# A change to a kernel

A Trainium2 kernel in raw Bass. Each change is traced through the code before it is run; then its result is given, and at the end why.

## The kernel

This version passes the check below. Parts that the changes do not touch are left out, as marked.

~~~python
from contextlib import ExitStack
import concourse.bass as bass
from concourse import mybir
F32 = mybir.dt.float32
F32R = mybir.dt.float32r
BF16 = mybir.dt.bfloat16
F16 = mybir.dt.float16
I32 = mybir.dt.int32
ALU = mybir.AluOpType
ACT = mybir.ActivationFunctionType
X = mybir.AxisListType.X
P = 128
BANK = 512
START = 1
# ... lines 15 to 17 left out
class Chain:
    def __init__(self, eng, sem, done=0, turn=None, per=0):
        self.eng, self.sem, self.done, self.turn, self.per, self.n = eng, sem, done, turn, per, 0
    def mark(self, ins):
        ins.then_inc(self.sem, 1)
        self.n += 1
        return ins
    def value(self):
        return self.done + self.n if self.turn is None else self.turn * self.per + (self.done + self.n)
    def wait(self):
        self.eng.wait_ge(self.sem, self.value())
    def link(self, ins):
        self.mark(ins)
        self.wait()
    def close(self):
        assert self.turn is None or self.n == self.per, (self.n, self.per)
        return self.n
def build(nc, I, out):
    B, C, IH, IW = I["x"].shape
    TXT = I["txt"].shape[1]
    D = C
    IMG = IH * IW
    N = IMG + TXT
    TPB = -(-N // P)
    LAST = N - (TPB - 1) * P
    NPAD = TPB * P
    T = B * TPB
    NCH = T * P // BANK
    TPC = BANK // P
    TAPS = 9
    G5 = 5
    PW = IW + 2
    PAIRS = [(0, 1), (3, 4), (6, 7), (2, 5), (8, None)]
    ROWS = 8
    CT = ROWS * IW
    HALF = CT // 2
    CPB = IH // ROWS
    E0, _, F = I["L0_ffn_w1"].shape
    E1 = I["L1_ffn_W1"].shape[0]
    HEADS = 8
    DH = D // HEADS
    assert T * P % BANK == 0 and F == P and D == 64
    def off(tap):
        return (tap // 3) * PW + tap % 3
    cols, at = {}, 0
    for name, n in (("tok_w2", G5 * P), ("a0_q", P), ("a0_k", P), ("a0_v", P), ("a0_o", P), ("f0_g", P),
                    ("f0_w1", E0 * P), ("a1_q", P), ("a1_k", P), ("a1_v", P), ("f1_g", P),
                    ("f1_w1", E1 * P)):
        cols[name] = at
        at += n
    WCOLS = at
    rows, at = {}, 0
    for name, n in (("f0_b1", E0), ("f1_b1", E1), ("tok_b1", 1), ("tok_b3", 1), ("a0_bq", 1), ("a0_bk", 1),
                    ("a0_bv", 1), ("a0_bo", 1), ("f0_gb", 1), ("f1_gb", 1), ("tok_b2", G5), ("f0_b2", E0 // 2),
# ... lines 72 to 75 left out
    with ExitStack() as ctx:
        def sb(name, shape, dt=F32, stack=ctx):
            return stack.enter_context(nc.sbuf_tensor(name, shape, dt))
        def sem(name):
            return ctx.enter_context(nc.semaphore(name))
        bank = [ctx.enter_context(nc.psum_tensor(f"bank{i}", [P, BANK], F32)) for i in range(8)]
        H = sb("H", [P, T, D])
        WS = sb("WS", [P, WCOLS], F32R)
        tok_w1 = sb("tok_w1", [P, G5, D])
        tok_w3 = sb("tok_w3", [P, G5, D])
# ... lines 86 to 94 left out
        E_PER = I["L0_attn_edge_index"].shape[1] // P
        edges_f = sb("edges_f", [P, 2, E_PER])
# ... lines 97 to 100 left out
        stored = sem("stored")
        ln_dve = sem("ln_dve")
        ln_centred = sem("ln_centred")
        ln_squared = sem("ln_squared")
        ln_var = sem("ln_var")
        ln_std = sem("ln_std")
        def W(name, i=0, n=P):
            return WS[:, cols[name] + i * P:cols[name] + i * P + n]
        def bcol(name, i=0, lo=0, hi=P):
            return bias[lo:hi, rows[name] + i:rows[name] + i + 1]
        LOADS = [0]
# ... lines 112 to 117 stand in the diff
        tok_w2_raw = sb("tok_w2_raw", [P, D * TAPS], F32, ctx_w)
        brow = sb("brow", [P, P], F32, ctx_w)
        wt = sb("wt", [D, 3, P], F32, ctx_w)
        edges = sb("edges", [P, 2, E_PER], I32, ctx_w)
        negative = sb("negative", [P, 2, E_PER], F32, ctx_w)
        e_max = sb("e_max", [P, 1], F32, ctx_w)
        e_top = sb("e_top", [1, 2], F32, ctx_w)
        HOTS = 4
        hot = sb("hot", [P, HOTS, 2, BANK], BF16, ctx_w)
        w_zeroed = sem("w_zeroed")
        edges_loaded = sem("edges_loaded")
        w_loaded = sem("w_loaded")
        edges_cast = sem("edges_cast")
        w_sorted = sem("w_sorted")
        w_rounded = sem("w_rounded")
        ident_set = sem("ident_set")
        tables_turned = sem("tables_turned")
        tables_copied = sem("tables_copied")
        hot_ready = sem("hot_ready")
        hot_used = sem("hot_used")
        counts_zeroed = sem("counts_zeroed")
# ... lines 139 to 144 stand in the diff
                LOADS[0] += 1
            e.dma_start(edges[:, :, :], I["L0_attn_edge_index"].rearrange("a (p j) -> p a j", p=P)).then_inc(edges_loaded, 16)
            load(gb[:, 0, :], I["L0_attn_gamma"].partition_broadcast(P))
            load(gb[:, 1, :], I["L0_attn_beta"].partition_broadcast(P))
            load(gb[:, 2, :], I["L0_ffn_gamma"].partition_broadcast(P))
            load(gb[:, 3, :], I["L0_ffn_beta"].partition_broadcast(P))
            load(row_bias[:, 0, :], I["L0_attn_bv"].partition_broadcast(P))
            load(row_bias[:, 1, :], I["L0_attn_bo"].partition_broadcast(P))
            load(f0_w2[:, :, :], I["L0_ffn_w2"].rearrange("e f n -> f e n"))
            load(f1_w2[:, :, :], I["L1_ffn_W2"].rearrange("e f n -> f e n"))
# ... lines 155 to 161 stand in the diff
                     I["L0_ffn_w1"].rearrange("e k m -> k e m"))
                load(half[:, cols["f1_w1"]:cols["f1_w1"] + E1 * P].rearrange("k (e m) -> k e m", e=E1),
                     I["L1_ffn_W1"].rearrange("e k m -> k e m"))
                load(half[:, cols["f0_g"]:cols["f0_g"] + E0], I["L0_ffn_gate_w"])
                load(half[:, cols["f1_g"]:cols["f1_g"] + E1], I["L1_ffn_gate_w"])
                for name in "qkvo":
                    for m in (0, D):
                        c = cols["a0_" + name] + m
                        load(half[:, c:c + D], I["L0_attn_W" + name])
                load(tok_w2_raw[lo:lo + D, :], I["L0_tok_W2"])
            for name, src, n in (("f0_b2", "L0_ffn_b2", E0), ("f1_b2", "L1_ffn_b2", E1)):
                load(brow[rows[name]:rows[name] + n // 2, :], I[src].rearrange("(p a) d -> p (a d)", a=2))
            w1_taps = I["L0_tok_W1"].rearrange("(c t) n -> t c n", t=TAPS)
            w3_taps = I["L0_tok_W3"].rearrange("(c t) n -> t c n", t=TAPS)
            b2_taps = I["L0_tok_b2"].rearrange("(o c t) -> t o c", t=TAPS, o=1)
            for g, pair in enumerate(PAIRS):
                for h, tap in enumerate(pair):
                    if tap is not None:
                        load(tok_w1[h * D:(h + 1) * D, g, :], w1_taps[tap])
                        load(tok_w3[h * D:(h + 1) * D, g, :], w3_taps[tap])
                        r = rows["tok_b2"] + g
                        load(brow[r:r + 1, h * D:(h + 1) * D], b2_taps[tap], allow_slow_non_contiguous=True)
            load(brow[rows["f0_b1"]:rows["f0_b1"] + E0, :], I["L0_ffn_b1"])
            load(brow[rows["f1_b1"]:rows["f1_b1"] + E1, :], I["L1_ffn_b1"])
            for name, src in (("tok_b1", "L0_tok_b1"), ("tok_b3", "L0_tok_b3"), ("a0_bq", "L0_attn_bq"),
                              ("a0_bk", "L0_attn_bk"), ("a0_bv", "L0_attn_bv"), ("a0_bo", "L0_attn_bo")):
                for m in (0, D):
                    load(brow[rows[name]:rows[name] + 1, m:m + D], I[src].rearrange("(o n) -> o n", o=1))
            load(brow[rows["f0_gb"]:rows["f0_gb"] + 1, 0:E0], I["L0_ffn_gate_b"].rearrange("(o n) -> o n", o=1))
# ... lines 191 to 196 stand in the diff
                   allow_small_or_imprecise_dtypes=True).then_inc(ident_set, 1)
# ... lines 198 to 211 stand in the diff
            for k in range(2):
                e.wait_ge(sel_set, k + 1)
                e.affine_select(out=sel_f[:, :, :], in_=sel_f[:, :, :], compare_op=ALU.not_equal, fill=1.0,
                                base=-32 * k, pattern=[[-1, max(E0, E1)], [0, D]],
                                channel_multiplier=1).then_inc(sel_set, 1)
            e.memset(head_rows[:, :], 0.0).then_inc(heads_set, 1)
            for k, r in enumerate(range(2 * DH)):
                e.wait_ge(heads_set, k + 1)
# ... lines 220 to 231 stand in the diff
            e.wait_ge(tables_turned, 1)
            e.activation(bias[:, :], bank[4][:, 0:NBIAS], ACT.Copy).then_inc(tables_copied, 1)
        def weights_vector(e):
            for t in range(TPC):
                e.memset(bank[t][:, :], 0.0).then_inc(counts_zeroed, 1)
            e.wait_ge(edges_loaded, 16)
            ids = Chain(e, edges_cast)
            ids.link(e.tensor_copy(edges_f[:, :, :], edges[:, :, :]))
            ids.link(e.tensor_scalar(negative[:, :, :], edges_f[:, :, :], 0.0, float(N), ALU.is_lt, ALU.mult))
            ids.link(e.tensor_tensor(edges_f[:, :, :], edges_f[:, :, :], negative[:, :, :], ALU.add))
            ids.link(e.tensor_reduce(e_max[:, :], edges_f[:, :, :].rearrange("p a j -> p (a j)"), X, ALU.max))
            e.wait_ge(ident_set, 1)
            with e.Fori(0, E_PER // HOTS) as i:
                for u in range(HOTS):
                    e.wait_ge(hot_used, i * HOTS + (u + 1))
                    for a in range(2):
                        e.tensor_scalar(hot[:, u, a, :], node[:, :],
                                        edges_f[:, a, bass.ds(i * HOTS + u, 1)], None,
                                        ALU.is_equal).then_inc(hot_ready, 1)
            for t in range(TPC):
# ... lines 252 to 274 stand in the diff
            top.link(e.tensor_copy(any_far[:, :], e_top[:, 1:2]))
# ... lines 276 to 288 stand in the diff
            for i in range(3):
                last = e.transpose(bank[5][:, i * D:(i + 1) * D], wt[:, i, :], ident[0:D, 0:D])
# ... lines 291 to 300 stand in the diff
        h1_lo = [sb(f"h1_lo{b}", [P, CT], F32R, ctx_t) for b in range(2)]
        NG = 3
# ... lines 303 to 315 stand in the diff
        t_halves = sem("t_halves")
        t_logit = sem("t_logit")
        t_gate = sem("t_gate")
        t_gated = sem("t_gated")
        t_out = sem("t_out")
        t_stored = sem("t_stored")
# ... lines 322 to 348 stand in the diff
            with e.Fori(0, TURNS) as i:
                def at(n, per=1):
                    return i * (UC * per) + n
                def first_product(c):
                    u, j = divmod(c, CPB)
                    if j == 0:
                        e.wait_ge(img_copied[u], i * 48 + 48)
                    e.wait_ge(t_relu, at(c + 1))
                    for g in range(G5):
                        for h in range(2):
                            mm = e.matmul(bank[c % 2][h * D:(h + 1) * D, 0:HALF], tok_w1[:, g, :],
                                          taps(g, u, j, h * ROWS // 2, (h + 1) * ROWS // 2),
                                          start=(g == 0), stop=(g == G5 - 1))
                    mm.then_inc(t_h, 1)
                def gate_logits(c):
                    if c == 0:
                        e.wait_ge(t_inH, i * (UB * TGROUPS) + 2)
                    e.wait_ge(t_split, at(c + 1) + START)
                    for g in range(G5):
                        k = c * G5 + g
                        b = bank[2 + k % 4]
                        e.wait_ge(t_gate, i * (UC * G5) + (k + 1))
                        e.matmul(b[:, 0:CT], W("tok_w2", g), h1_hi[c % 2][:, :], start=True, stop=False)
                        e.matmul(b[:, 0:CT], W("tok_w2", g), h1_lo[c % 2][:, :], start=False, stop=True).then_inc(t_logit, 1)
                def last_product(c):
                    e.wait_ge(t_gated, i * (UC * G5) + (c + 1) * G5 + START)
                    e.wait_ge(t_stored, at(c + 1))
                    for g in range(G5):
                        for h in range(2):
                            mm = e.matmul(bank[6 + c % 2][h * D:(h + 1) * D, 0:HALF], tok_w3[:, g, :],
                                          gated[c % 2][:, g, h * HALF:(h + 1) * HALF],
                                          start=(g == 0), stop=(g == G5 - 1))
# ... lines 381 to 389 left out
                for u in range(UB):
                    for k in range(0, TPB, TPC):
                        r = u * TGROUPS + k // TPC
                        if r == 0:
                            e.wait_ge(t_stored, at(UC + 2))
                            e.wait_ge(t_gate, i * (UC * G5) + (UC * G5 + 4))
                        e.wait_ge(t_inH, i * (UB * TGROUPS) + (r + 1))
# ... lines 397 to 400 left out
        def tok_scalar(e):
            e.sem_inc(t_relu, 2)
            e.sem_inc(t_gate, 4)
            with e.Fori(0, TURNS) as i:
                for c in range(UC + 1):
# ... lines 406 to 414 left out
                    if c >= 1:
                        for g in range(G5):
                            k = (c - 1) * G5 + g
                            e.wait_ge(t_logit, i * (UC * G5) + (k + 1 + START))
                            e.wait_ge(t_gated, i * (UC * G5) + max(k + 1 - NG, 0) + START)
                            e.activation(gate[k % NG][:, :], bank[2 + k % 4][:, 0:CT], ACT.Sigmoid,
                                         bias=bcol("tok_b2", g)).then_inc(t_gate, 1)
        def tok_vector(e):
            e.sem_inc(t_stored, 2)
            e.sem_inc(t_inH, 2)
            e.wait_ge(img_zeroed, 3 * UB)
            with e.Fori(0, TURNS) as i:
                def split(c):
                    e.wait_ge(t_relu, i * UC + (c + 3))
                    e.wait_ge(t_logit, i * (UC * G5) + max(c - 1, 0) * G5 + START)
# ... lines 430 to 432 left out
                    e.tensor_tensor(h1_lo[c % 2][:, :], h1[c % 2][:, :], hi[:, :].bitcast(F32),
                                    ALU.subtract).then_inc(t_split, 1)
                def store(c):
                    u, j = divmod(c, CPB)
                    e.wait_ge(t_out, i * UC + (c + 1 + START))
                    if j == 0:
                        e.wait_ge(t_turned, i * (UB * TGROUPS) + START)
# ... lines 440 to 445 left out
                for c in range(UC):
                    u, j = divmod(c, CPB)
# ... lines 448 to 450 left out
                    for g in range(G5):
                        e.wait_ge(t_gate, i * (UC * G5) + (c * G5 + g + 1 + 4))
                        e.tensor_tensor(gated[c % 2][:, g, :].rearrange("p (h w) -> p h w", w=IW),
                                        gate[(c * G5 + g) % NG][:, :].rearrange("p (h w) -> p h w", w=IW),
                                        taps(g, u, j), ALU.mult).then_inc(t_gated, 1)
                    if c >= 1:
                        store(c - 1)
                store(UC - 1)
                for u in range(UB):
                    for k in range(0, TPB, TPC):
                        r = u * TGROUPS + k // TPC
                        e.wait_ge(t_turned, i * (UB * TGROUPS) + (r + 1 + START))
                        whole = k + TPC < TPB
                        n, hi = (TPC, P) if whole else (1, IMG % P)
                        e.tensor_copy(H[0:hi, bass.ds(i * (UB * TPB) + (u * TPB + k), n), :],
# ... lines 466 to 471 stand in the diff
        NORMS = 4
        LN_LINKS = B + 1 + B + 1
        def rows_of(t, b):
            return t[:, b * TPB:(b + 1) * TPB, :]
        def over_d(t2, b):
            return t2[:, b * TPB:(b + 1) * TPB].unsqueeze(2).broadcast_to([P, TPB, D])
        def over_t(v):
            return v.unsqueeze(1).broadcast_to([P, TPB, D])
        def norm_vector(e, k, src, affine=None):
            ch = Chain(e, ln_dve, k * LN_LINKS)
# ... lines 482 to 485 left out
            for b in range(B):
                e.tensor_tensor(rows_of(Y, b), rows_of(src, b), over_d(stat[:, 1, :], b),
                                ALU.subtract).then_inc(ln_centred, 1)
# ... lines 489 to 497 left out
            if affine is not None:
# ... lines 499 to 501 left out
                for b in range(B):
                    e.wait_ge(ln_gamma, (affine // 2) * B + b + 1)
                    e.wait_ge(ln_beta, (affine // 2) * B + b + 1)
                    e.tensor_tensor(rows_of(H, b), rows_of(H, b), rows_of(Y, b), ALU.add).then_inc(ln_gamma_in, 1)
# ... lines 506 to 513 left out
        def norm_gpsimd(e, affine):
            for b in range(B):
                e.tensor_tensor(rows_of(H, b), rows_of(H, b), over_t(gb[:, affine + 1, :]), ALU.add).then_inc(ln_beta, 1)
# ... lines 517 to 521 left out
        ctx_n = ExitStack()
# ... lines 523 to 525 left out
        ctx_n.close()
# ... lines 527 to 535 left out
        def double_chunk(e, tr, done, k, tokens, n):
            e.wait_ge(tr["turned"], turned_by(tr, done, max(k + 1 - DUPS, 0)))
            e.activation(tr["dup"][k % DUPS][:, 0:n, :, :], tokens.unsqueeze(2).broadcast_to([P, n, 2, D]),
                         ACT.Copy).then_inc(tr["doubled"], 1)
# ... lines 540 to 547 left out
        def high_chunk(e, tr, done, k, n, hi):
            e.wait_ge(tr["turned"], turned_by(tr, done, k + 1))
            e.activation(hi, tr["banks"][k % len(tr["banks"])][:, 0:n * P], ACT.Copy).then_inc(tr["high"], 1)
        def low_chunk(e, tr, done, k, n, hi, lo):
            e.wait_ge(tr["high"], turned_by(tr, done, k + 1))
            e.tensor_tensor(lo, tr["banks"][k % len(tr["banks"])][:, 0:n * P], hi.bitcast(F32),
                            ALU.subtract).then_inc(tr["low"], 1)
# ... lines 555 to 562 left out
        def ffn(name, E, w2, kind, into, k, C0, N0, P0, L0, norms):
            st = ExitStack()
# ... lines 565 to 569 left out
            LG = sb(f"{name}_LG", [P, T, E], F32, st)
            WH = sb(f"{name}_WH", [P, T, E], F32R, st)
            keep = ExitStack()
# ... lines 573 to 575 left out
            keep.close()
            keep = ExitStack()
# ... lines 578 to 583 left out
            keep.close()
# ... lines 585 to 600 left out
            st.close()
# ... lines 602 to 604 left out
            def a_tensor(e):
                with e.Fori(0, TURNS_A) as i:
# ... lines 607 to 622 left out
            def a_scalar(e):
                with e.Fori(0, TURNS_A) as i:
# ... lines 625 to 635 left out
            def a_vector(e):
                with e.Fori(0, TURNS_A) as i:
# ... lines 638 to 651 left out
            def b_vector(e):
                ch = Chain(e, g_dve, L0)
                L, top, pos, ex = LG[:, :, :], red[:, 0, :], red[:, 1, :], red[:, 2, :]
                places = place[:, :].unsqueeze(1).broadcast_to([P, T, E])
                e.wait_ge(place_set, k + 1)
                if kind == "gelu":
                    ch.link(e.tensor_reduce(top, L, X, ALU.max))
                    e.tensor_tensor(L, L, over_e(top), ALU.subtract).then_inc(g_exp, 1)
                    e.wait_ge(g_act, k + 1)
                    ch.link(e.tensor_reduce(top, L, X, ALU.add))
                    ch.link(e.reciprocal(top, top))
                    ch.link(e.tensor_tensor(L, L, over_e(top), ALU.mult))
                def best(oh, values, top):
                    ch.link(e.tensor_reduce(top, values, X, ALU.max))
                    ch.link(e.tensor_tensor(oh, values, over_e(top), ALU.is_equal))
# ... lines 667 to 669 left out
                first, second, rest = oh1[:, :, :], oh2[:, :, :], oh3[:, :, :]
                best(first, L, top)
                ch.link(e.scalar_tensor_tensor(out=rest, in0=first, scalar=MASKED, in1=L, op0=ALU.mult, op1=ALU.add))
                best(second, rest, red[:, 3, :])
                if kind == "gelu":
                    ch.link(e.tensor_tensor(first, first, second, ALU.add))
                    ch.link(e.tensor_tensor(L, L, first, ALU.mult))
                else:
                    e.tensor_tensor(ex, red[:, 3, :], top, ALU.subtract).then_inc(g_exp, 1)
# ... lines 679 to 682 left out
                    ch.link(e.tensor_tensor(first, first, over_e(red[:, 4, :]), ALU.mult))
                    ch.link(e.tensor_tensor(second, second, over_e(red[:, 5, :]), ALU.mult))
                    ch.link(e.tensor_tensor(L, first, second, ALU.add))
                ch.link(e.tensor_copy(WH[:, :, :], L))
                ch.link(e.tensor_tensor(L, L, WH[:, :, :].bitcast(F32), ALU.subtract))
                assert ch.close() == GATE_LINKS, ch.n
# ... lines 689 to 692 left out
            def loop_chunks(e, body):
                body(0, 0, 0, False)
                body(1, 1, 1, False)
                with e.Fori(0, (NCH - 3) // 2) as i:
# ... lines 697 to 700 left out
            def c_gpsimd(e):
# ... lines 702 to 712 left out
                def beta(c):
                    h = tiles(H, c)
                    e.tensor_tensor(h, h, gb[:, 3, :].unsqueeze(1).broadcast_to([P, TPC, D]), ALU.add).then_inc(G["n_beta"], 1)
                widen(0, 0, True)
                def body(c, par, past, last):
                    if not last:
# ... lines 719 to 726 left out
            def c_tensor(e):
# ... lines 728 to 753 left out
                def output(c, x):
# ... lines 755 to 759 left out
                    e.matmul(y[(x % 2) * D:(x % 2 + 1) * D, :], w2[:, x, :], hid[x % RING][:, :],
                             start=True, stop=True, skip_group_check=True).then_inc(used, 1)
# ... lines 762 to 772 left out
                def body(c, par, past, last):
                    for x in range(E):
                        if x == min(4, E // 2 - 1) and past:
                            turn_out(c - 1, 1 - par)
                        if x == E - 7 and not last:
                            turn_tokens(c + 1)
                        if x == E - 3 and not last:
# ... lines 780 to 782 left out
                        elif x % 2 == 1 and not last:
# ... lines 784 to 786 left out
                        elif not last:
# ... lines 788 to 791 left out
            def copy_spread(e, c, p):
# ... lines 793 to 798 left out
                else:
                    e.activation(wb[p % 2][:, :], bank[2 + p % 2][:, :], ACT.Copy).then_inc(wb_copied, 1)
            N_LINKS = (9, 7)
            def norm_step(e, c, w, step):
                y, src = tiles(Y, c), tiles((Y, H)[w], c)
                s = cs[w]
                ch = Chain(e, G[f"n{w}_dve"], (0, 2, 3, 5)[step], c, N_LINKS[w])
# ... lines 806 to 808 left out
                elif step == 1:
                    ch.link(e.tensor_tensor(y, src, s[:, 1, :].unsqueeze(2).broadcast_to([P, TPC, D]), ALU.subtract))
# ... lines 811 to 825 left out
            def c_scalar(e):
                def weights_in(c, par):
# ... lines 828 to 830 left out
                    e.activation(GS[par][:, :], bank[6][:, :], ACT.Copy).then_inc(w_ready, 1)
                def double(c):
                    e.wait_ge(x_turned, c + C0)
                    e.activation(x_dup[:, :, :, :], tiles(Y, c).unsqueeze(2).broadcast_to([P, TPC, 2, D]),
                                 ACT.Copy).then_inc(x_doubled, 1)
                def high(c, par):
# ... lines 837 to 839 left out
                    e.activation(XH[par][:, :], bank[6][:, :], ACT.Copy).then_inc(x_high, 1)
# ... lines 841 to 871 left out
            def c_vector(e):
# ... lines 873 to 879 left out
                def low(c, par):
                    e.wait_ge(x_high, c + (C0 + 1))
                    e.tensor_tensor(XL[par][:, :], bank[6][:, :], XH[par][:, :].bitcast(F32),
                                    ALU.subtract).then_inc(x_low, 1)
# ... lines 884 to 927 left out
        NS = len(SPANS)
# ... lines 929 to 993 left out
        def later_vector(e):
            with e.Fori(0, B // VB) as i:
                for u in range(VT + 3):
# ... lines 997 to 999 left out
                    if 1 <= u <= VT:
# ... lines 1001 to 1006 left out
                        e.tensor_tensor(vVL[s % 2][:, 0:w], af[s % 2][:, 0:w], vVH[s % 2][:, 0:w].bitcast(F32),
                                        ALU.subtract).then_inc(VS["v_low"], 1)
# ... lines 1009 to 1041 left out
        def a0_gpsimd(e):
            e.memset(vx[:, :, :, :], 0.0).then_inc(A["vx_set"], 1)
            e.wait_ge(A["vx_set"], 1 + START)
            e.memset(vx[:, :, :, DH:DH + 1], 1.0).then_inc(A["vx_set"], 1)
# ... lines 1046 to 1114 left out
        def a0_scalar(e):
            with e.Fori(0, B) as i:
# ... lines 1117 to 1131 left out
                for g in range(2):
                    e.wait_ge(A["o_ready"], i * HEADS + 4 * (g + 1) + START)
                    e.activation(oT[:, g, :], bank[6 + g][:, :], ACT.Copy).then_inc(A["o_copied"], 1)
                e.wait_ge(A["att_turned"], i * TPC + (TPC + START))
                e.activation(AH[:, 0:BANK], bank[2][:, :], ACT.Copy).then_inc(A["att_high"], 1)
                e.wait_ge(A["w_ready"], i + (1 + START))
                e.activation(ot[:, :], bank[3][:, :], ACT.Identity, bias=bcol("a0_bo")).then_inc(A["w_biased"], 1)
        def copy_probs(e, i, n, done):
# ... lines 1140 to 1144 left out
            if done == "p_copied_a":
                e.activation(dst, src, ACT.Copy).then_inc(A[done], 1)
            else:
                e.tensor_copy(dst, src).then_inc(A[done], 1)
        def a0_vector(e):
            with e.Fori(0, B) as i:
# ... lines 1151 to 1156 left out
                e.tensor_tensor(ql[:, :], qf[:, :], qh[:, :].bitcast(F32), ALU.subtract).then_inc(A["q_low"], 1)
# ... lines 1158 to 1160 left out
                e.tensor_tensor(ks[D:P, :], kf[D:P, :], ks[D:P, :].bitcast(F32), ALU.subtract).then_inc(A["k_low"], 1)
                e.wait_ge(A["vx_set"], 2 + START)
                e.wait_ge(A["v_turned"], i + (1 + START))
                e.tensor_copy(vx[:, :, :, 0:DH], bank[7][:, :].rearrange("p (t c) -> p t c", c=P)[:, :, 0:D]
                              .rearrange("p t (h d) -> p t h d", d=DH)).then_inc(A["v_stored"], 1)
# ... lines 1166 to 1177 left out
                for t in range(TPC):
                    o = bank[t % 2][:, 0:2 * P].rearrange("p (h x) -> p h x", x=32)
                    e.wait_ge(A["o_turned"], i * TPC + (t + 1 + START))
                    e.reciprocal(rsum[:, t, :], o[:, :, DH]).then_inc(A["r_ready"], 1)
# ... lines 1182 to 1188 left out
                e.tensor_tensor(AL[:, 0:BANK], bank[2][:, :], AH[:, 0:BANK].bitcast(F32), ALU.subtract).then_inc(A["att_low"], 1)
# ... lines 1190 to 1227 left out
        def far_gpsimd(e):
# ... lines 1229 to 1231 left out
            for n in t_sems:
                e.sem_inc(t_sems[n], B * NS)
        def far_tensor(e):
            e.sem_inc(FS["hot_used"], 2)
            with e.Fori(0, TPB) as q:
                with e.Fori(0, E_PER // 2) as j:
                    e.wait_ge(FS["zeroed"], q + (1 + START))
                    for u in range(2):
                        e.wait_ge(FS["hot_ready"], q * SLOTS + j * 2 + (u + 1 + START))
# ... lines 1241 to 1243 left out
                        mm.then_inc(FS["hot_used"], 1)
                e.wait_ge(FS["hot_ready"], q * SLOTS + (SLOTS + START))
# ... lines 1246 to 1248 left out
                mm.then_inc(FS["hot_used"], 1)
# ... lines 1250 to 1293 left out
        def far_scalar(e):
            with e.Fori(0, TPB) as q:
                with e.Fori(0, B) as b:
                    r = q * B + b
                    for m in range(JOBS):
                        e.wait_ge(FS["job_done"], r * JOBS + (m + 1 + START))
                        n = SPANS[m][1] // P if m < NS else 1
                        first = b * TPB + m * TPC if m < NS else b * TPB + q
                        e.activation(f_dup[:, 0:n, :, :], Y[:, bass.ds(first, n), :].unsqueeze(2).broadcast_to([P, n, 2, D]),
                                     ACT.Copy).then_inc(FS["doubled"], 1)
                        e.wait_ge(FS["turned"], r * JOBS + (m + 1 + START))
                        e.activation(f_xh[:, 0:n * P], bank[0][:, 0:n * P], ACT.Copy).then_inc(FS["high"], 1)
                    with e.Fori(0, HEADS) as h:
# ... lines 1307 to 1311 left out
                        for k, (c, w) in enumerate(SPANS):
                            e.wait_ge(FS["p_turned"], u * NS + (k + 1 + START))
                            e.activation(f_prob[:, c:c + w], bank[k][:, 0:w], ACT.Copy).then_inc(FS["copied"], 1)
                    e.wait_ge(FS["att_turned"], r + (1 + START))
                    e.activation(f_ah[:, :], bank[0][:, 0:P], ACT.Copy).then_inc(FS["att_high"], 1)
        def far_vector(e):
# ... lines 1318 to 1323 left out
            e.sem_inc(FS["unit_done"], 1)
            e.sem_inc(FS["job_done"], 1)
            with e.Fori(0, TPB) as q:
# ... lines 1327 to 1329 left out
                def hot_keys(buf, ids):
                    for k, (c, w) in enumerate(SPANS):
                        a = e.tensor_scalar(buf[:, c:c + w], node[:, 0:w], ids(k), None, ALU.is_equal)
                    a.then_inc(FS["hot_ready"], 1)
                with e.Fori(0, E_PER // 2) as j:
                    for u in range(2):
                        e.wait_ge(FS["hot_used"], q * SLOTS + j * 2 + (u + 1 + START))
                        e.tensor_scalar(hotq[u][:, :], node[:, 0:P], eq[:, bass.ds(j * 2 + u, 1)], None, ALU.is_equal)
                        hot_keys(hotk[u], lambda k: ekr[:, k, bass.ds(j * 2 + u, 1)])
                e.wait_ge(FS["hot_used"], q * SLOTS + (SLOTS + 1 + START))
                hot_keys(hotk[0], lambda k: selfk[:, k:k + 1])
                e.wait_ge(FS["hot_used"], q * SLOTS + (SLOTS + 2 + START))
# ... lines 1342 to 1349 left out
                with e.Fori(0, B) as b:
# ... lines 1351 to 1353 left out
                    for m in range(JOBS):
# ... lines 1355 to 1375 left out
                        e.sem_inc(FS["job_done"], 1)
# ... lines 1377 to 1394 left out
                    e.sem_inc(FS["att_ready"], 1)
                    e.wait_ge(FS["att_high"], r + (1 + START))
                    e.tensor_tensor(f_al[:, :], bank[0][:, 0:P], f_ah[:, :].bitcast(F32), ALU.subtract).then_inc(FS["att_low"], 1)
# ... lines 1398 to 1403 left out
                    e.sem_inc(FS["unit_done"], 1)
# ... lines 1405 to 1477 left out
        def a1_tensor(e):
            e.wait_ge(Z["set"], 8 + START)
            with e.Fori(0, B) as i:
                def projections(k):
# ... lines 1482 to 1489 left out
                    product(e, bank[4][:, 0:w], W("a1_v"), hi, lo).then_inc(Z["qkv_ready"], 1)
# ... lines 1491 to 1502 left out
                def scores(j, c):
# ... lines 1504 to 1510 left out
                    if diagonal:
                        lo = j * P - c * BANK
                        e.matmul(s[:, lo:w], ident_bf[:, :], later[:, 0:w - lo], start=False, stop=False,
                                 skip_group_check=True)
# ... lines 1515 to 1544 left out
        def a1_scalar(e):
            with e.Fori(0, B) as i:
# ... lines 1547 to 1553 left out
                for k, (c, w) in enumerate(SPANS):
# ... lines 1555 to 1558 left out
                    e.activation(qf1[k % 2][:, 0:w], bank[2][:, 0:w], ACT.Copy, scale=1.0 / 8.0).then_inc(Z["q_scaled"], 1)
                    e.wait_ge(Z["k_low"], i * NS + (k + START))
                    e.activation(kf1[:, 0:w], bank[3][:, 0:w], ACT.Copy).then_inc(Z["k_copied"], 1)
                    e.wait_ge(Z["v_turned"], i * NS + (k + START))
                    e.activation(vf1[:, 0:w], bank[4][:, 0:w], ACT.Copy).then_inc(Z["v_copied"], 1)
# ... lines 1564 to 1587 left out
        def a1_vector(e):
            e.wait_ge(Z["set"], 8 + START)
            with e.Fori(0, B) as i:
                low_chunk(e, b_tr, i * NS, 0, SPANS[0][1] // P, QH[:, 0:BANK], QL[:, 0:BANK])
                for k, (c, w) in enumerate(SPANS):
# ... lines 1593 to 1600 left out
                    e.tensor_tensor(QL[:, c:c + w], qf1[k % 2][:, 0:w], QH[:, c:c + w].bitcast(F32),
                                    ALU.subtract).then_inc(Z["q_low"], 1)
                    e.wait_ge(Z["k_high"], i * NS + (k + 1 + START))
                    e.tensor_tensor(KS[D:P, c:c + w], kf1[D:P, 0:w], KS[D:P, c:c + w].bitcast(F32),
                                    ALU.subtract).then_inc(Z["k_low"], 1)
# ... lines 1606 to 1650 left out
        def started():
            return [t_split, t_logit, t_out, t_turned, t_gated, *t_sems.values(), *VS.values(), *A.values(),
# ... lines 1653 to 1677 left out
        def _(e):
            run(e, 0)
            for b in range(B):
                e.dma_start(out[b, 0:(TPB - 1) * P, :].rearrange("(t p) d -> p t d", p=P),
                            H[:, b * TPB:(b + 1) * TPB - 1, :]).then_inc(stored, 16)
                e.dma_start(out[b, (TPB - 1) * P:N, :], H[0:LAST, (b + 1) * TPB - 1, :]).then_inc(stored, 16)
# ... lines 1684 to 1719 left out
~~~

## The check

Each version is built for the chip and then run in the instruction-level simulator with its race detector on. The run must end, and the outputs must be finite and agree with the reference within bounds. A version can fail by a data race, a semaphore race, a deadlock, NaN or inf, wrong values, a read of memory that it has not written, or a refusal by the build. The simulator fills memory that was never written with NaN and refuses most reads of bytes that still belong to an earlier tile. The race detector takes semaphore waits and drains, with what follows from them, as order. Queue order serves between TensorE's matmuls and transposes, except in the row-tile case below; on another engine it does not order a compute instruction's write after an earlier compute instruction's read, whatever the distance. It also counts as data races, when nothing orders them, two engines on one PSUM bank and 32-partition quadrant, reads included; two matmuls from different row tiles of one tiling mode into one bank and quadrant; and two Pool instructions in which different Q7 cores both read or both write the same 16 partitions, the cores being counted from each operand's start partition. A wait on an engine's compute instruction covers its earlier compute instructions. Most reads of SBUF or PSUM bytes last written under another tensor's name are refused, padding included.

## Change 1, to the kernel above

~~~diff
--- before.py
+++ after.py
@@ -112,6 +112,13 @@
         def stage_end(e, k):
             e.drain().then_inc(stage_done, 1)
             e.wait_ge(stage_done, 5 * k)
+        ctx_i = ExitStack()
+        PIX = PW * PW
+        UB = 2
+        img = [[sb(f"img_{n}{b}", [P, PIX + PW], F32, ctx_i) for b in range(UB)] for n in ("col", "row")]
+        img_zeroed = sem("img_zeroed")
+        img_loaded = [sem(f"img_loaded{b}") for b in range(UB)]
+        img_copied = [sem(f"img_copied{b}") for b in range(UB)]
         ctx_w = ExitStack()
         WF = sb("WF", [P, WCOLS], F32, ctx_w)
         sel_f = sb("sel_f", [P, max(E0, E1), D], F32, ctx_w)
@@ -139,6 +146,15 @@
         mask_thresholded = sem("mask_thresholded")
         sel_set = sem("sel_set")
         heads_set = sem("heads_set")
+        def load_image(e, b):
+            u = b % UB
+            col, row = img[0][u], img[1][u]
+            e.dma_start(col[0:D, 0:PIX].rearrange("c (h w) -> c h w", w=PW)[:, 1:IH + 1, 1:IW + 1],
+                        I["x"][b]).then_inc(img_loaded[u], 16)
+            e.wait_ge(img_loaded[u], (b // UB + 1) * 16)
+            e.dma_start(col[D:P, 0:PIX - 1], col[0:D, 1:PIX]).then_inc(img_copied[u], 16)
+            e.dma_start(row[0:D, 0:PIX], col[0:D, 0:PIX]).then_inc(img_copied[u], 16)
+            e.dma_start(row[D:P, 0:PIX - PW], col[0:D, PW:PIX]).then_inc(img_copied[u], 16)
         def weights_sync(e):
             def load(dst, src, **kw):
                 e.dma_start(dst, src, **kw).then_inc(w_loaded, 16)
@@ -155,7 +171,7 @@
             for i, name in enumerate("qkv"):
                 for m in (0, D):
                     load(wt[0:D, i, m:m + D], I["L1_attn_W" + name])
-            e.wait_ge(w_zeroed, 5)
+            e.wait_ge(w_zeroed, 6 + B)
             for lo in (0, D):
                 half = WF[lo:lo + D, :]
                 load(half[:, cols["f0_w1"]:cols["f0_w1"] + E0 * P].rearrange("k (e m) -> k e m", e=E0),
@@ -191,6 +207,9 @@
             load(brow[rows["f1_gb"]:rows["f1_gb"] + 1, 0:E1], I["L1_ffn_gate_b"].rearrange("(o n) -> o n", o=1))
             for b in range(B):
                 load(H[IMG % P:IMG % P + TXT, b * TPB + TPB - 1, :], I["txt"][b])
+            e.wait_ge(img_zeroed, 2 * UB)
+            for b in range(UB):
+                load_image(e, b)
             e.wait_ge(w_loaded, 16 * LOADS[0])
         def weights_gpsimd(e):
             e.iota(node[:, :], pattern=[[1, BANK]], base=0, channel_multiplier=0,
@@ -198,14 +217,19 @@
             e.memset(brow[:, :], 0.0).then_inc(w_zeroed, 1)
             e.memset(tok_w1[:, :, :], 0.0).then_inc(w_zeroed, 1)
             e.memset(tok_w3[:, :, :], 0.0).then_inc(w_zeroed, 1)
-            e.memset(WF[:, :], 0.0).then_inc(w_zeroed, 1)
-            e.memset(H[:, :, :], 0.0).then_inc(w_zeroed, 1)
+            for c, n in ((cols["f0_g"], P), (cols["f1_g"], P), (cols["tok_w2"] + (G5 - 1) * P + D, D)):
+                e.memset(WF[:, c:c + n], 0.0).then_inc(w_zeroed, 1)
+            for b in range(B):
+                e.memset(H[:, (b + 1) * TPB - 1, :], 0.0).then_inc(w_zeroed, 1)
             e.memset(ident[:, :], 0.0).then_inc(ident_set, 1)
             e.wait_ge(ident_set, 2)
             e.affine_select(out=ident[:, :], in_=ident[:, :], compare_op=ALU.not_equal, fill=1.0, base=0,
                             pattern=[[-1, P]], channel_multiplier=1).then_inc(ident_set, 1)
             e.wait_ge(ident_set, 3)
             e.tensor_copy(ident_bf[:, :], ident[:, :]).then_inc(ident_set, 1)
+            for which in range(2):
+                for u in range(UB):
+                    e.memset(img[which][u][:, :], 0.0).then_inc(img_zeroed, 1)
             for s in started():
                 e.sem_inc(s, START)
             e.memset(sel_f[:, :, :], 0.0).then_inc(sel_set, 1)
@@ -220,12 +244,27 @@
                 e.affine_select(out=head_rows[:, :], in_=head_rows[:, :], compare_op=ALU.not_equal, fill=1.0,
                                 base=-(r // DH) * D - r % DH, pattern=[[-DH, HEADS]],
                                 channel_multiplier=1).then_inc(heads_set, 1)
+            e.wait_ge(heads_set, 2 * DH + 1)
+            e.wait_ge(w_rounded, 1)
+            e.tensor_tensor(WS[D:P, :], WF[D:P, :], WS[D:P, :].bitcast(F32), ALU.subtract).then_inc(w_rounded, 1)
             for t in range(TPC):
                 e.wait_ge(mask_thresholded, t + 1)
                 e.affine_select(out=mask0[:, t, :], in_=mask0[:, t, :], compare_op=ALU.not_equal, fill=0.0,
                                 base=t * P, pattern=[[-1, BANK]], channel_multiplier=1).then_inc(ident_set, 1)
         def weights_scalar(e):
-            e.wait_ge(w_sorted, 1)
+            e.wait_ge(w_loaded, 16 * LOADS[0])
+            e.wait_ge(tables_turned, 2)
+            for i, name in enumerate(("a1_q", "a1_k", "a1_v")):
+                for m in (0, D):
+                    c = cols[name] + m
+                    e.activation(WF[:, c:c + D], bank[5][:, i * D:(i + 1) * D], ACT.Copy).then_inc(w_sorted, 1)
+            for g, pair in enumerate(PAIRS):
+                for h, tap in enumerate(pair):
+                    if tap is not None:
+                        c = cols["tok_w2"] + g * P + h * D
+                        e.activation(WF[:, c:c + D], tok_w2_raw[:, :].rearrange("p (c t) -> p t c", t=TAPS)[:, tap, :],
+                                     ACT.Copy).then_inc(w_sorted, 1)
+            e.wait_ge(w_sorted, 6 + TAPS)
             e.activation(WS[:, :], WF[:, :], ACT.Copy).then_inc(w_rounded, 1)
             e.wait_ge(sel_set, 3)
             e.activation(SEL[:, :, :], sel_f[:, :, :], ACT.Copy).then_inc(w_rounded, 1)
@@ -252,23 +291,7 @@
                 e.wait_ge(hot_used, HOTS + E_PER)
                 e.tensor_scalar(mask0[:, t, :], bank[t][:, :], 0.5, MASKED, ALU.is_lt,
                                 ALU.mult).then_inc(mask_thresholded, 1)
-            e.wait_ge(w_loaded, 16 * LOADS[0])
-            for i, name in enumerate(("a1_q", "a1_k", "a1_v")):
-                e.wait_ge(tables_turned, 2)
-                for m in (0, D):
-                    c = cols[name] + m
-                    e.tensor_copy(WF[:, c:c + D], bank[5][:, i * D:(i + 1) * D]).then_inc(edges_cast, 1)
-            for g, pair in enumerate(PAIRS):
-                for h, tap in enumerate(pair):
-                    if tap is not None:
-                        c = cols["tok_w2"] + g * P + h * D
-                        e.tensor_copy(WF[:, c:c + D], tok_w2_raw[:, :].rearrange("p (c t) -> p t c", t=TAPS)[:, tap, :]
-                                      ).then_inc(edges_cast, 1)
-            e.wait_ge(edges_cast, 4 + 6 + TAPS)
-            e.sem_inc(w_sorted, 1)
-            e.wait_ge(w_rounded, 1)
-            e.tensor_tensor(WS[D:P, :], WF[D:P, :], WS[D:P, :].bitcast(F32), ALU.subtract).then_inc(w_rounded, 1)
-            top = Chain(e, edges_cast, 4 + 6 + TAPS)
+            top = Chain(e, edges_cast, 4)
             e.wait_ge(tables_turned, 3)
             top.link(e.tensor_reduce(e_top[:, 0:1], bank[6][0:1, 0:P], X, ALU.max))
             top.link(e.tensor_scalar(e_top[:, 1:2], e_top[:, 0:1], float(BANK), None, ALU.is_ge))
@@ -276,13 +299,16 @@
         def weights_tensor(e):
             e.sem_inc(hot_used, HOTS)
             e.wait_ge(counts_zeroed, TPC)
-            with e.Fori(0, E_PER // HOTS) as i:
-                for u in range(HOTS):
-                    e.wait_ge(hot_ready, i * (2 * HOTS) + 2 * (u + 1))
-                    for t in range(TPC):
-                        mm = e.matmul(bank[t][:, :], hot[:, u, 0, t * P:(t + 1) * P], hot[:, u, 1, :],
-                                      start=False, stop=False, skip_group_check=True)
-                    mm.then_inc(hot_used, 1)
+            def count(first, last):
+                with e.Fori(first, last) as i:
+                    for u in range(HOTS):
+                        e.wait_ge(hot_ready, i * (2 * HOTS) + 2 * (u + 1))
+                        for t in range(TPC):
+                            mm = e.matmul(bank[t][:, :], hot[:, u, 0, t * P:(t + 1) * P], hot[:, u, 1, :],
+                                          start=False, stop=False, skip_group_check=True)
+                        mm.then_inc(hot_used, 1)
+            turn_at = E_PER // HOTS * 3 // 4
+            count(0, turn_at)
             e.wait_ge(ident_set, 3)
             e.wait_ge(w_loaded, 16 * LOADS[0])
             e.transpose(bank[4][:, 0:P], brow[:, :], ident[:, :]).then_inc(tables_turned, 1)
@@ -291,10 +317,9 @@
             last.then_inc(tables_turned, 1)
             e.wait_ge(edges_cast, 4)
             e.transpose(bank[6][0:1, 0:P], e_max[:, :], ident[:, :]).then_inc(tables_turned, 1)
+            count(turn_at, E_PER // HOTS)
         ctx_w.close()
         ctx_t = ExitStack()
-        PIX = PW * PW
-        img = [[sb(f"img_{n}{b}", [P, PIX + PW], F32, ctx_t) for b in range(2)] for n in ("col", "row")]
         tokT = [sb(f"tokT{b}", [P, NPAD], F32, ctx_t) for b in range(2)]
         h1 = [sb(f"h1_{b}", [P, CT], F32, ctx_t) for b in range(2)]
         h1_hi = [sb(f"h1_hi{b}", [P, CT], F32R, ctx_t) for b in range(2)]
@@ -303,13 +328,9 @@
         gate = [sb(f"gate{b}", [P, CT], F32, ctx_t) for b in range(NG)]
         gated = [sb(f"gated{b}", [P, G5, CT], F32, ctx_t) for b in range(2)]
         GROUP = [(0, off(0)), (0, off(3)), (0, off(6)), (1, off(2)), (0, off(8))]
-        UB = 2
         UC = UB * CPB
         TURNS = B // UB
         TGROUPS = -(-TPB // TPC)
-        img_zeroed = sem("img_zeroed")
-        img_loaded = [sem(f"img_loaded{b}") for b in range(UB)]
-        img_copied = [sem(f"img_copied{b}") for b in range(UB)]
         t_h = sem("t_h")
         t_relu = sem("t_relu")
         t_split = sem("t_split")
@@ -322,27 +343,15 @@
         t_turned = sem("t_turned")
         t_inH = sem("t_inH")
         def tok_sync(e):
-            e.wait_ge(img_zeroed, 2 * UB)
-            for b in range(B):
-                u = b % UB
-                col, row = img[0][u], img[1][u]
-                if b >= UB:
-                    e.wait_ge(t_gated, (b - UB + 1) * CPB * G5 + START)
-                e.dma_start(col[0:D, 0:PIX].rearrange("c (h w) -> c h w", w=PW)[:, 1:IH + 1, 1:IW + 1],
-                            I["x"][b]).then_inc(img_loaded[u], 16)
-                e.wait_ge(img_loaded[u], (b // UB + 1) * 16)
-                e.dma_start(col[D:P, 0:PIX - 1], col[0:D, 1:PIX]).then_inc(img_copied[u], 16)
-                e.dma_start(row[0:D, 0:PIX], col[0:D, 0:PIX]).then_inc(img_copied[u], 16)
-                e.dma_start(row[D:P, 0:PIX - PW], col[0:D, PW:PIX]).then_inc(img_copied[u], 16)
+            for b in range(UB, B):
+                e.wait_ge(t_gated, (b - UB + 1) * CPB * G5 + START)
+                load_image(e, b)
         def taps(g, u, j, lo=0, hi=ROWS):
             which, o = GROUP[g]
             o += (j * ROWS + lo) * PW
             n = hi - lo
             return img[which][u][:, o:o + n * PW].rearrange("p (h w) -> p h w", w=PW)[:, :, 0:IW]
         def tok_gpsimd(e):
-            for which in range(2):
-                for u in range(UB):
-                    e.memset(img[which][u][:, :], 0.0).then_inc(img_zeroed, 1)
             for u in range(UB):
                 e.memset(tokT[u][:, :], 0.0).then_inc(img_zeroed, 1)
         def tok_tensor(e):
@@ -466,6 +475,7 @@
                                       bank[2 + r % 2][0:hi, :].rearrange("p (t c) -> p t c", c=P)[:, 0:n, 0:D]
                                       ).then_inc(t_inH, 1)
         ctx_t.close()
+        ctx_i.close()
         assert TPB % TPC == 1
         Y = sb("Y", [P, T, D])
         stat = sb("stat", [P, 4, T])
~~~

### Trace

1. The diff, hunk by hunk.
- Hunk 1: `img` (four tiles `[P, PIX + PW]`), `UB`, `img_zeroed`, `img_loaded`, `img_copied` move ahead of `ctx_w`, `img` into `ctx_i`.
- Hunk 2: `load_image(e, b)` holds the four image DMAs and the `img_loaded` wait.
- Hunk 3: the sync wait on `w_zeroed` goes from 5 to `6 + B`.
- Hunk 4: sync waits `img_zeroed >= 2 * UB` and loads images 0 and 1 in the weights stage.
- Hunk 5: the `WF` and `H` memsets shrink to parts; four `img` memsets join `weights_gpsimd`.
- Hunk 6: the `WS[D:P]` subtract moves to GpSimd behind `heads_set` and `w_rounded >= 1`; the copies into `WF` from `bank[5]` and `tok_w2_raw` move to ScalarE, counted on `w_sorted`.
- Hunk 7: VectorE loses those copies, their waits and the subtract; `top` starts at 4.
- Hunk 8: the count loop is split at `turn_at`; the transposes into banks 4, 5, 6 sit between the parts.
- Hunks 9 to 12: old declarations removed, `tok_sync` loads b = 2 onward, `tok_gpsimd` keeps the `tokT` memsets, `ctx_i.close()`.

2. `w_zeroed`. Increments: `brow`, `tok_w1`, `tok_w3` give 3, three `WF` pieces give 6, B pieces of `H` give `6 + B`. The wait is the full total, from one engine. Loads into `WF`, `brow` and `H` all follow it.

3. Is all of `WF` written before `activation(WS[:, :], WF[:, :])`? `tok_w2`: groups 0 to 3 get both 64-column halves by copy; group 4 is `(8, None)`, first half copied, second half is the memset at `cols["tok_w2"] + 4 * 128 + 64`, 64 wide. `a0_q/k/v/o`: loaded for m = 0, 64 and lo = 0, 64, whole. `f0_g`, `f1_g`: memset 128 wide, then the first E columns loaded. `f0_w1`, `f1_w1`: loaded in both halves. `a1_q/k/v`: six copies over 128 partitions. All twelve names are covered.

4. Is all of `H` written before the first norm? The name suggests IMG = 256, and `assert TPB % TPC == 1` with `hi = IMG % P` does not fit that: TPB = 3 fails the assert and `hi` would be 0. So real sizes differ; what holds is TPB = 4m + 1 with the text in the last tile. The copy loop: `whole = k + TPC < TPB` gives n = 4, hi = 128 for k = 0 … TPB − 5, covering tiles 0 … TPB − 2 in full; k = TPB − 1 writes rows `0:IMG % P` of the last tile. That tile is the one zeroed, `(b + 1) * TPB - 1`, and text lands on it after the wait. No unwritten row remains for the norm to read.

5. `img_zeroed`. Weights stage: four memsets bring it to 4, sync waits 4, the exact total, before DMAs into `img`. Tok stage: two `tokT` memsets bring it to 6, and `tok_vector` waits `3 * UB` = 6. The later increments follow the stage barrier. Each `img` tile is memset whole, so padding read through `taps` is written under its own name.

6. Image DMAs. b = 0: `img_loaded[0]` wait 16, copies take `img_copied[0]` to 48; b = 1 likewise on index 1. These are not waited on in the weights stage, but `img` lives in `ctx_i`, and `first_product` waits `img_copied[u] >= i * 48 + 48`. b = 2: waits `t_gated >= CPB * G5 + START`, then `img_loaded[0] >= 32`, copies reach 96 for i = 1. Counts equal the old ones. `ctx_i` opens before `ctx_w` and closes after `ctx_t`, so the nesting is proper; the space total cannot be formed, since several shapes are left out.

7. ScalarE copies. `w_loaded >= 16 * LOADS[0]` covers `tok_w2_raw`; the order in which the stage functions are traced is left out, and `weights_tensor` uses the same expression. `tables_turned >= 2` is the last `bank[5]` transpose. Copies: 6 + 9 taps = 15 increments, wait `6 + TAPS` = 15, so the `WF` read follows its own engine's writes. The zeroed piece reaches ScalarE through memset, sync wait, loads, `w_loaded`. The strided source is a later-dim element step in SBUF, which is legal. During these reads of `bank[5]` TensorE writes `bank[6]`, then banks 0 to 3: different banks. The `bank[4]` read and VectorE's `bank[6]` read have no rival engine.

8. `w_rounded`. Increments: WS copy (ScalarE, 1), SEL copy (ScalarE), subtract (GpSimd, after its wait). Can the wait `>= 1` be met by another increment? Only the SEL copy, a later instruction of the same engine, whose completion covers the earlier one; the subtract is behind the wait itself. SEL needs `sel_set >= 3`, raised by GpSimd before that wait. No printed wait exists at 2; any later wait is in lines left out.

9. The subtract on GpSimd. All three operands are SBUF and start at partition 64, so the cores line up with their own partitions. The check counts cores from each operand's start partition, so this instruction has cores 0 to 3 on partitions 64 to 127, while the `WF` memsets had cores 4 to 7 writing them. Are they ordered? Memset, `w_zeroed`, loads, `w_loaded`, ScalarE copy, `w_rounded` form a chain of waits. Neighbours: `heads_set >= 2 * DH + 1` = 17 is one memset plus 16 selects, and covers all earlier Pool work. The following `mask0` selects have no wait on the subtract, but touch other bytes; the rule is taken here as about the same memory, and `WS`, `WF` have no later Pool access in this stage. The output is float32r; the Trainium skill does not say whether GpSimd may write it, so a refusal is possible but not shown.

10. The split count. `count(0, turn_at)` then `count(turn_at, E_PER // HOTS)`: i keeps absolute values, waits run 2, 4, 6, 8 at i = 0 and end at `2 * E_PER`. At the split TensorE waits `ident_set >= 3`, `w_loaded`, `edges_cast >= 4`; none depends on VectorE's hot loop, since the `ids` chain precedes it. Sync's `img_zeroed` wait depends only on GpSimd, and all loads are already issued. Transposes clear written-bits only in banks 4 to 6, per the Trainium skill, "PSUM — Partial Sum Buffer", so the sums in banks 0 to 3 survive. `mask0` still waits `hot_used >= HOTS + E_PER`. `top` from 4 matches four `ids` links, next waits 5, 6, 7. VectorE's dropped waits guarded only the moved work. No cycle: GpSimd waits on ScalarE, ScalarE on TensorE's transposes.

11. Weighing. No fault is certain. The residual risks are a build refusal (float32r output on GpSimd, SBUF space with `img` live beside `WF`) and a Pool-core report around the subtract. The riskiest new access is that subtract, closed by `e.wait_ge(heads_set, 2 * DH + 1)` and `e.wait_ge(w_rounded, 1)`. The forecast is a pass.

Verdict before the run: it passes the check (chance of passing: 66 in 100).

### Result

The version failed with a data race.

~~~text
RaceCondition: Serialization hazard (Pool instruction with Q7 core 0 reading SBUF partitions 64-79 then Pool instruction with Q7 core 4 reading SBUF partitions 64-79): the earlier instruction is Pool instruction #44 and engine Pool is only synchronized with Pool instructions through #43 when the current instruction issues; two Q7 cores both reading, or both writing, the same 16 SBUF partitions at the same time can corrupt data and hang the Pool engine (seen on trn2 hardware). Make the Pool engine wait for the earlier instruction's completion before it issues the current one.
Earlier instruction:
I-381 :  PL TensorTensor wait:S[w_rounded]>=1 out=[dt.float32r@WS_set+311296:[[4864, 64], [1, 4864]]] in=[dt.float32@WF_set+311296:[[4864, 64], [1, 4864]], dt.float32@WS_set+311296:[[4864, 64], [1, 4864]]] op=AluOpType.subtract  update:S[w_rounded]++1
Current instruction:
I-383 :  PL TensorScalarAffineSelect wait:S[mask_thresholded]>=1 out=[dt.bfloat16@mask0_set:[[2048, 128], [1, 512]]] in=[R[Pool_zero], dt.bfloat16@mask0_set:[[2048, 128], [1, 512]]] base=0 pattern=[[-1, 512]] channel_multiplier=1 compare_op=AluOpType.not_equal fill_value=nan  update:S[ident_set]++1
~~~

## Trying a fix

Step 9 saw that no wait parts the subtract from the `mask0` selects, but cleared it because the bytes differ. The hazard concerns partitions. Instruction #44 (I-381), the subtract moved to Pool, starts its operands at partition `D` = 64, so core 0 reads 64-79. The select I-383 starts at 0, so core 4 reads 64-79. Its only wait, `mask_thresholded >= 1`, counts VectorE work that does not depend on the subtract; Pool is synchronized only through #43.

The repair must make Pool wait for the subtract's completion before any select. `w_rounded` receives three increments: `WS` copy, `SEL` copy and subtract. Only a wait for 3 necessarily includes the subtract. One wait ahead of the loop covers all `TPC` selects. Before the subtract, `heads_set >= 2 * DH + 1` already closes the same gap.

~~~diff
--- before.py
+++ after.py
@@ -248,4 +248,5 @@
             e.wait_ge(w_rounded, 1)
             e.tensor_tensor(WS[D:P, :], WF[D:P, :], WS[D:P, :].bitcast(F32), ALU.subtract).then_inc(w_rounded, 1)
+            e.wait_ge(w_rounded, 3)
             for t in range(TPC):
                 e.wait_ge(mask_thresholded, t + 1)
~~~

The wait for 3 is the full total, so Pool has its own subtract complete before the first select. It cannot close a cycle: the `SEL` copy needs `sel_set >= 3`, which Pool raises earlier, and the `WS` copy already precedes the subtract. No space is added. The remaining risk is a second fault hidden behind the first, in the moved image loads or the shortened memsets, whose printed counts agree. A pass is likely. Chance of passing: 88 in 100.

The patched version passed the check.

The patched version passed, so the run confirms that a completion wait between the subtract and the selects cures the hazard; it was not run on a chip. The wait is real order. It gives up the overlap of the subtract with the first `mask0` select, and it also holds Pool for the `SEL` copy, which the selects do not need. The moved subtract stays on GpSimd. The printed code shows no second place to mend.

## Why change 1 failed

The deciding rule comes from the check: it counts cores from each operand's start partition and names partitions, not tensors. Before the change the subtract ran on VectorE, and the `mask0` selects followed `head_rows` selects that also start at partition 0, so each core kept its own partitions.

The message reports the hazard as seen on trn2. The Trainium skill, "GPSIMD Engine Reference", agrees that consecutive Pool instructions are no barrier between cores.

The trace in hindsight. Step 9 reached the pair and dismissed it: "The following `mask0` selects have no wait on the subtract, but touch other bytes; the rule is taken here as about the same memory". That reading was assumed. The check's wording is "different Q7 cores both read or both write the same 16 partitions", with no mention of bytes or tensors.

Step 11 called the subtract "closed by" the `heads_set` and `w_rounded >= 1` waits. Both precede it, so neither makes the selects wait for it. The opening of step 9, "so the cores line up with their own partitions", holds only among the subtract's three operands; against the selects, its cores 0 to 3 stand on the partitions of cores 4 to 7.

The counts in steps 2, 5, 7 and 9 (6 + B; 4 and 6; 15; 17) hold on recount. The feared refusal over float32r output or space did not occur; the patched version keeps that subtract on GpSimd.

To carry over. When an instruction on GpSimd has operands that start at another partition than those of the Pool instructions before or after it, map cores to partitions for all of them, whatever tensors they touch. Where different cores both read or both write the same 16 partitions, the later instruction must be ordered after the earlier one's completion, by a semaphore wait or a drain.
